# A change to a kernel

A Trainium2 kernel in raw Bass. Each change is traced through the code before it is run; then its result is given, and at the end why.

## The inputs

From the reference program:

~~~python
kernel_name = 'mk_vit_tower_d1_tok_img512_r4_1c4fde'
~~~

The reference program's inputs, by name, type and shape:

~~~text
x: float32 [8, 512, 64, 2]
L0_tok_w1: float32 [64, 8]
L0_tok_w2: float32 [64, 8]
L0_tok_w3: float32 [64, 64]
L0_tok_w4: float32 [64, 8]
L0_tok_w5: float32 [64, 8]
L0_tok_w6: float32 [64, 64]
L0_tok_w7: float32 [64, 8]
L0_tok_w8: float32 [64, 8]
L0_tok_w9: float32 [64, 64]
L0_tok_w10: float32 [64, 8]
L0_tok_w11: float32 [64, 8]
L0_tok_w12: float32 [64, 64]
L0_tok_alpha: float32 [1]
L0_tok_gamma: float32 [1]
L0_attn_norm_g: float32 [128]
L0_attn_norm_b: float32 [128]
L0_attn_W_in: float32 [256, 128]
L0_attn_W_res: float32 [256, 256]
L0_attn_A: float32 [256]
L0_attn_W_B: float32 [256, 128]
L0_attn_w_delta: float32 [128]
L0_attn_b_delta: float32 []
L0_attn_ro_g: float32 [256]
L0_attn_ro_b: float32 [256]
L0_attn_W_ro: float32 [128, 256]
L0_attn_b_ro: float32 [128]
L0_attn_W_gate: float32 [128, 128]
L0_attn_b_gate: float32 [128]
L0_ffn_Wa: float32 [3, 160, 160]
L0_ffn_ba: float32 [3, 160]
L0_ffn_Ws: float32 [3, 160, 160]
L0_ffn_bs: float32 [3, 160]
~~~

## The kernel

This version passes the check below. Parts that the changes do not touch are left out, as marked.

~~~python
from contextlib import ExitStack
import numpy as np
import concourse.bass as bass
from concourse import mybir
F32 = mybir.dt.float32
F16 = mybir.dt.float16
BF16 = mybir.dt.bfloat16
I32 = mybir.dt.int32
ALU = mybir.AluOpType
ACT = mybir.ActivationFunctionType
AX_X = mybir.AxisListType.X
B, L, C = 8, 512, 64
D = C // 8
P = 128
NA = 4
NQ = L // P
NT = NQ * B
H = 256
NH = H // P
# ... lines 20 to 22 left out
AHEAD = 9
# ... lines 24 to 33 left out
REGIONS = 4
# ... lines 35 to 40 left out
def build(nc, x, w_wall, w_mats, w_rows, out):
    ctx = ExitStack()
    with ctx:
# ... lines 44 to 77 left out
        early = ys[:, :, :].rearrange("p n t -> p (n t)")
        x_t = early[:, 0:B * L].rearrange("p (b l) -> p b l", b=B)
        wall_sq = early[:, B * L:B * L + 512]
        rounded = early[:, B * L + 512:B * L + 1024].bitcast(F16).rearrange("p (i l) -> p i l", i=2)
        res_abs = early[:, B * L + 1024:B * L + 1536]
# ... lines 83 to 119 left out
        h_all = sb("h_all", [P, NT, P])
        gate_all = sb("gate_all", [P, NT, P])
        xn = sb("xn", [P, B, 1 + L])
        xd = sb("xd", [P, 2 * P * B])
        z_all = sb("z_all", [P, NT])
# ... lines 125 to 134 left out
        delta = sb("delta", [P, NT])
        sp_tmp = sb("sp_tmp", [P, 3, NT])
# ... lines 137 to 150 left out
        PS = ctx.enter_context(nc.psum_tensor("PS", [P, 8, 512], F32))
        PRE = [PS[:, i, :].rearrange("p (r m t b) -> p r m t b", r=REGIONS, m=NH, b=B) for i in range(2)]
        X = [PS[:, 2 + a, :] for a in range(NA)]
        TURNED16 = X[0].bitcast(F16)[:, 0:P]
        OUT = PS[:, 6, 0:NA * PV].rearrange("p (a w) -> p a w", a=NA)
        SPARE = PS[:, 6, NA * PV:512]
        MISC = PS[:, 7, :]
        SPREAD = MISC[:, 288:292]
        KEPT = MISC[:, 512 - P:512]
# ... lines 160 to 198 left out
        prob_ready = sem("prob_ready")
# ... lines 200 to 219 left out
        xd_ready = sem("xd_ready")
# ... lines 221 to 225 left out
        sigma_ready = sem("sigma_ready")
# ... lines 227 to 243 left out
        gate_scaled = sem("gate_scaled")
        r_diff_ready = sem("r_diff_ready")
        r_blend = sem("r_blend")
        r_base_ready = sem("r_base_ready")
        h2_ready = sem("h2_ready")
        ln_stat_a = sem("ln_stat_a")
        ln_stats = sem("ln_stats")
        ln_var_ready = sem("ln_var_ready")
        ln_pow_ready = sem("ln_pow_ready")
        ln_dev_ready = sem("ln_dev_ready")
        r_out = sem("r_out")
        out_done = sem("out_done")
        halves_moved = sem("halves_moved")
        sigma_third = sem("sigma_third")
        sigma_last = sem("sigma_last")
        sp_first = sem("sp_first")
        ssm_halved = sem("ssm_halved")
        sp_first_ready = sem("sp_first_ready")
        FREE, TWO_FREE, FOUR_FREE, EIGHT_FREE, ROWS_FREE = 1, 2, 4, 8, NH * B
        start_free = (r_dev_ready, ln_stats)
        start_two_free = (ln_dev_ready, readout_scaled, r_gelu, h2_ready)
        def tile_q(j):
            return j // B
        def tiles_at(work, p, newest):
            for lag in range(3):
                j = newest - lag
                if 0 <= j < NT:
                    work(p + STEPS * lag, j)
# ... lines 272 to 277 stand in the diff
        FIRST_READ = FIRST_DECAY + 1
        LAGS = 5
        IN_SCAN = (BODIES - FIRST_READ) * 4
        FULL = NT - B
        SPLIT = NT - B + B // 2
        HALF = P // 2
        THIRD = HALF // 2
        FED_EARLY = STEPS - 4
        assert IN_SCAN == SPLIT
        def h_of(j):
            return h_all[:, j, :] if j < FULL else h_last[:, j - FULL, :]
        def gate_of(j):
            return gate_all[:, j, :] if j < FULL else gate_last[:, j - FULL, :]
        sums_last = [one[:, FULL:NT, :] for one in (h_all, gate_all)]
        def last_quarter(j):
            pair, late = (j - FULL) % (B // 2), (j - FULL) // (B // 2)
            return pair * 2 * P + late * P
        def fed_for(j):
            return (j // 4 if j < FULL else 2 * (NQ - 1) + (j - FULL) // 2 if j < SPLIT else 2 * NQ - 1) * 8 + 8
        def body_readouts(readout, t, i):
            n = (i - FIRST_READ) * 4 + t // 4
            active = range(LAGS) if not isinstance(i, int) else range(min(LAGS, n + 1))
            readout(t % 4, n, (t // 4) % 2, active)
        def rest_of_readouts(readout):
            for n in range(IN_SCAN, NT + LAGS - 1):
                for u in range(4):
                    readout(u, n, n % 2, range(max(0, n - NT + 1), LAGS), alone=True)
        def read_banks(n, e):
# ... lines 306 to 312 left out
        def _(sp):
# ... lines 314 to 317 left out
            sp.wait_ge(h_ready, NT)
            for half in range(2):
                for side in range(2):
                    rows_to, rows_from = (slice(n * HALF, n * HALF + HALF) for n in (side, half))
                    sp.dma_start(h_last[rows_to, half * B // 2:half * B // 2 + B // 2, :],
                                 h_all[rows_from, FULL + side:NT:2, :]).then_inc(halves_moved, 16)
            sp.wait_ge(gate_scaled, NT)
            for half in range(2):
                for side in range(2):
                    rows_to, rows_from = (slice(n * HALF, n * HALF + HALF) for n in (side, half))
                    sp.dma_start(gate_last[rows_to, half * B // 2:half * B // 2 + B // 2, :],
                                 gate_all[rows_from, FULL + side:NT:2, :]).then_inc(halves_moved, 16)
# ... lines 330 to 332 left out
            for j in range(FULL, NT):
# ... lines 334 to 339 left out
            sp.wait_ge(out_done, 16 * (NT + B))
        @block.gpsimd
        def _(pool):
# ... lines 343 to 349 left out
            pool.sem_inc(sigma_ready, ROWS_FREE)
# ... lines 351 to 360 left out
            g.memset(half_col[:, :], 0.5)
            g.memset(exp_up[:, :], SHIFT * float(D) ** -0.5)
            g.memset(minus_one[:, :], -1.0)
            g.memset(xn[:, :, 0:1], 0.0)
            g.memset(keep_row[:, :], KEEP)
            g.memset(r_eps[:, 0:1], H * EPS / LEAK ** 2)
            g.memset(r_eps[:, 1:2], H * EPS)
            g.memset(ro_pair[:, :, P:P + 1], -1.0 / H)
            g.memset(values[:, :, :, C:PV], 1.0).then_inc(const_ready, 1)
            def root(first, last, n):
                pool.wait_ge(sc_step, n)
                g.tensor_tensor(s_two[:, first:last], s_col[:, first:last], minus_half[:, :].to_broadcast([P, last - first]), ALU.pow
                                ).then_inc(sc_root, 1)
            def low_part(j, a):
                pool.wait_ge(prob_ready, j * NA + a + 1)
                if j > 0:
                    pool.wait_ge(pv_done, (j - 1) * NA + a + 1)
                g.tensor_tensor(prob_lo[:, a, :], prob[:, a, :], prob_hi[:, a, :], ALU.subtract).then_inc(prob_lo_ready, 1)
            def norm_root(j):
                pool.wait_ge(stat_ready, j + 1)
                small_j = small[:, j % 2, :]
                g.tensor_tensor(small_j[:, 2:4], small_j[:, 0:2], minus_half[:, :].to_broadcast([P, 2]), ALU.pow).then_inc(norm_ready, 1)
            def gate_scale(j):
                pool.wait_ge(norm_ready, j + 1)
                if j > 1:
                    pool.wait_ge(gate_raw, j - 1)
                small_j = small[:, j % 2, :]
                g.tensor_scalar(small_j[:, 4:5], small_j[:, 0:1], small_j[:, 2:3], small_j[:, 3:4], ALU.mult, ALU.mult
# ... lines 389 to 398 stand in the diff
                pool.wait_ge(mix_made, 1)
                pool.wait_ge(scaled, 2)
                for b in range(B):
                    last = g.tensor_scalar(mix_s[:, b, :], mix[:, :], inv_s[:, b:b + 1], None, ALU.mult)
                last.then_inc(mix_ready, 1)
            root(0, 1, 1)
            pool.wait_ge(rows_loaded, 16)
            g.memset(mix[:, 1:2], 1.0)
            g.memset(mix[:, 3:4], 1.0)
            g.tensor_copy(mix[:, 0:1], alpha_col)
            g.tensor_copy(mix[:, 2:3], gamma_col).then_inc(mix_made, 1)
            root(1, B, 2)
            mixes()
            for j in range(AHEAD - 1):
                for a in range(NA):
                    low_part(j, a)
                norm_root(j)
                gate_scale(j)
            for i in range(FIRST_DECAY):
                for p in range(STEPS):
                    tiles_at(work, p, i + AHEAD)
            def readout(u, n, e, active, alone=False):
                def blend_ends(j):
                    now = h_of(j)
                    if j == FULL:
                        pool.wait_ge(halves_moved, 16 * 8)
                    pool.wait_ge(r_diff_ready, j + 1)
                    g.tensor_tensor(r_diff, r_diff, gate_of(j), ALU.mult
# ... lines 427 to 463 left out
            pool.wait_ge(h_ready, NT)
            pool.wait_ge(gate_scaled, NT)
# ... lines 466 to 473 left out
        def _(act):
# ... lines 475 to 495 left out
                                  ).then_inc(rounded_ready, 1)
            def weights_of(j, a):
                if a == 0:
                    act.wait_ge(turned_ready, j + 1)
                if j > 0:
                    act.wait_ge(prob_lo_ready, (j - 1) * NA + a + 1)
                a_.activation(prob[:, a, :], X[a], ACT.Exp, scale=e_col[:, j % B:j % B + 1], bias=exp_up[:, :])
            def high_part(j, a):
                if j > 0:
                    act.wait_ge(pv_done, (j - 1) * NA + a + 1)
                a_.activation(prob_hi[:, a, :], X[a], ACT.Exp, scale=e_col[:, j % B:j % B + 1], bias=exp_up[:, :]).then_inc(prob_ready, 1)
            def heads(j):
                act.wait_ge(coef_ready, j + 1)
                for k in range(2):
                    last = a_.activation(o_mul[:, k, :], OUT[:, 2 * k, 0:C], ACT.Copy, scale=coef[:, 2 * k:2 * k + 1])
                last.then_inc(o_ready, 1)
            def gate_tanh(j):
                act.wait_ge(gate_raw, j + 1)
                a_.activation(gate_all[:, j, :], gate_pre[:, :], ACT.Tanh, scale=0.5).then_inc(gate_ready, 1)
            def gate_half(j):
                act.wait_ge(gate_ready, j + 1)
                a_.activation(gate_all[:, j, :], gate_all[:, j, :], ACT.Identity, scale=0.5, bias=half_col[:, :]).then_inc(gate_scaled, 1)
            def work(p, j):
                a = of_a(p, 8, 2)
                if a is not None:
                    weights_of(j, a)
                a = of_a(p, 9, 2)
                if a is not None:
# ... lines 524 to 532 stand in the diff
                pre = PRE[t % 2][:, r, :, t // 2, :]
                a_.activation(y16[:, :].rearrange("p (m b) -> p m b", m=NH), pre, ACT.Tanh, scale=back).then_inc(y16_ready, 1)
                a_.activation(ys[:, :, bass.ds(i * STEPS + (1 + t), 1)].rearrange("p (m b) o -> p m (b o)", m=NH), pre,
                              ACT.Tanh, scale=back).then_inc(acted, 1)
                a_.activation(kp[:, :].rearrange("p (m b) -> p m b", m=NH), pre, ACT.Copy, scale=keep_scale
                              ).then_inc(kp_ready, 1)
            for b in range(5):
                square(b)
            evacuate(0, 0)
            evacuate(0, 1)
            for b in range(5, B):
                square(b)
            evacuate(0, 2)
            evacuate(0, 3)
            for j in range(AHEAD - 1):
                weights_of(j, 0)
                weights_of(j, 1)
                high_part(j, 0)
                if j == 0:
                    evacuate(1, 0)
                high_part(j, 1)
                if j == 0:
                    evacuate(1, 1)
                weights_of(j, 2)
                if j + 1 < B:
                    evacuate(j + 1, 2)
                high_part(j, 2)
                weights_of(j, 3)
# ... lines 561 to 569 left out
            for p in range(8, STEPS):
                work(p, AHEAD - 1)
                if p == 13:
                    gate_tanh(AHEAD - 2)
# ... lines 574 to 578 left out
            for i in range(FIRST_DECAY):
                for t in range(STEPS):
                    scan(t, i, i % REGIONS)
                    if t == 5 and i < AHEAD - 1:
# ... lines 583 to 586 left out
                    tiles_at(work, t, i + AHEAD)
# ... lines 588 to 626 left out
            a_.activation(sp_tmp[:, 0, FULL:NT], sp_tmp[:, 0, FULL:NT], ACT.Exp, scale=-1.0).then_inc(sp_ready, 1)
            act.wait_ge(pv_done, NA * NT)
            for t in range(STEPS):
                scan(t, FIRST_DECAY, FIRST_DECAY % REGIONS)
# ... lines 631 to 633 left out
            for i in range(FIRST_READ, BODIES):
                for t in range(STEPS):
                    scan(t, i, i % REGIONS)
# ... lines 637 to 643 left out
        def _(dve):
# ... lines 645 to 660 left out
            def wall_norms():
# ... lines 662 to 668 left out
                seq(v.reduce_max(col_max[:, :], X[0], AX_X))
# ... lines 670 to 681 left out
                    v.tensor_scalar(pick_s[:, k, at], s_col[:, at], pat[:, k:k + 1], None, ALU.mult)
                seq(v.tensor_tensor(s_two[:, at], s_col[:, at], s_col[:, at], ALU.mult))
                v.scalar_tensor_tensor(e_col[:, at], inv_s[:, at], float(D) ** -0.5, inv_s[:, at], ALU.mult, ALU.mult
                                       ).then_inc(scaled, 1)
            def stack(b, k):
                n_ = b * 4 + k
                dve.wait_ge(rounded_ready, n_ + 1)
                if k < 2:
                    out_, exact = (q_stack, k_stack)[k][:, b, :], pick_s[:, k, b:b + 1]
                    v.scalar_tensor_tensor(out_, PS[:, n_ % 2, :], exact, rounded[:, k, :], ALU.mult, ALU.subtract).then_inc(stacked, 1)
                else:
                    vals = values[:, b * NQ + 2 * (k - 2):b * NQ + 2 * (k - 2) + 2, :, :].rearrange("p n a w -> p (n a) w")
                    v.scalar_tensor_tensor(vals[:, :, PV:VW], PS[:, n_ % 2, :].rearrange("p (a c) -> p a c", c=C), s_col[:, b:b + 1],
                                           vals[:, :, 0:C], ALU.mult, ALU.subtract).then_inc(stacked, 1)
            def in_magnitudes():
                seq(v.tensor_scalar(ro_tmp[:, :], in_raw, -1.0, None, ALU.mult))
                seq(v.tensor_tensor(ro_tmp[:, :], ro_tmp[:, :], in_raw, ALU.max))
            def row_bounds():
                v.tensor_tensor(gate_t[:, P:P + 1], cols[:, 0:1], cols[:, 2:3], ALU.mult)
                v.reduce_max(setup[:, 17:18], ro_tmp[:, :], AX_X)
                seq(v.tensor_scalar(setup[:, 20:22], cols[:, 0:2], -1.0, None, ALU.mult))
                seq(v.tensor_tensor(setup[:, 20:22], setup[:, 20:22], cols[:, 0:2], ALU.max))
                v.scalar_tensor_tensor(setup[:, 18:19], setup[:, 20:21], NORM_MAX, setup[:, 21:22], ALU.mult, ALU.add
                                       ).then_inc(bounds_ready, 1)
                v.tensor_tensor(setup[:, 11:12], cols[:, 1:2], cols[:, 2:3], ALU.mult).then_inc(cvec_ready, 1)
            def all_bounds():
                dve.wait_ge(bounds_turned, 1)
# ... lines 709 to 722 stand in the diff
                for m in range(NH):
                    last = v.tensor_scalar(ro_s[:, m, :], ro_raw[:, m, :], ro_g_cols[:, m:m + 1], float(H) ** 0.5, ALU.mult, ALU.mult)
                last.then_inc(ro_scaled, 1)
            def first_states():
                v.memset(y16[:, :], 0.0).then_inc(y16_ready, 1)
                v.memset(y_lo[:, :], 0.0).then_inc(lo_ready, 1)
                v.memset(kp[:, :], 0.0).then_inc(kp_ready, 1)
                v.memset(kp_lo[:, :], 0.0).then_inc(kp_lo_ready, 1)
            def place_keep():
                dve.wait_ge(const_ready, 3)
                v.tensor_copy(KEPT, keep_row[:, :]).then_inc(keep_placed, 1)
            def take_bounds():
                dve.wait_ge(bounds_spread, 1)
                dve.wait_ge(rows_loaded, 16)
                v.tensor_tensor(setup[:, 12:13], SPREAD[:, 3:4], b_delta_col, ALU.add)
                v.tensor_copy(setup[:, 19:22], SPREAD[:, 0:3]).then_inc(bounds_taken, 1)
            def reach_of_sum():
                dve.wait_ge(bounds_taken, 1)
                seq(v.tensor_tensor(setup[:, 22:23], setup[:, 20:21], setup[:, 21:22], ALU.mult))
                seq(v.scalar_tensor_tensor(setup[:, 22:23], setup[:, 22:23], P / H, setup[:, 19:20], ALU.mult, ALU.add))
                seq(v.tensor_scalar(setup[:, 22:23], setup[:, 22:23], 2.0 ** -100, None, ALU.max))
            def powers_of_two():
                seq(v.scalar_tensor_tensor(setup[:, 4:5], setup[:, 22:23], 2.0 ** -12, setup[:, 19:20], ALU.mult, ALU.max))
                for one in (setup[:, 4:5], setup[:, 22:23]):
                    seq(v.tensor_scalar(one.bitcast(I32), one.bitcast(I32), 0x7F800000, None, ALU.bitwise_and))
            def inverse_powers():
                v.reciprocal(setup[:, 5:6], setup[:, 4:5])
# ... lines 750 to 777 left out
            def top_of(j, a):
                dve.wait_ge(scored, j * NA + a + 1)
                v.reduce_max(top[:, a:a + 1], X[a], AX_X).then_inc(top_ready, 1)
# ... lines 781 to 802 left out
            def low_part(j, a):
                dve.wait_ge(prob_ready, j * NA + a + 1)
# ... lines 805 to 836 left out
                b, q = j % B, j // B
                v.tensor_scalar(xn[:, b, 1 + q * P:1 + q * P + P], MISC[:, 0:P], cols[:, 0:1], cols[:, 1:2], ALU.mult, ALU.add).then_inc(xn_ready, 1)
            def difference(j):
                b, q = j % B, j // B
                now, last = (xn[:, b, 1 + q * P - back:1 + q * P - back + P] for back in range(2))
                dst = xd[:, :].rearrange("p (q t b) -> p q t b", q=2, b=B)
                dve.wait_ge(xn_ready, j + 1)
                v.scalar_tensor_tensor(dst[:, q % 2, :, b], last, -KEEP, now, ALU.mult, ALU.add).then_inc(xd_ready, 1)
            def gate_in(j):
                dve.wait_ge(gated, j + 1)
                dve.wait_ge(gscale_ready, j + 1)
                if j > 0:
                    dve.wait_ge(gate_ready, j)
                v.tensor_copy(z_all[:, j:j + 1], MISC[:, P:P + 1])
                v.scalar_tensor_tensor(gate_pre[:, :], MISC[:, 0:P], small[:, j % 2, 4:5], b_gate_row, ALU.mult, ALU.add
                                       ).then_inc(gate_raw, 1)
            def work(p, j):
                a = of_a(p, 1, 1)
                if a is not None:
                    top_of(j, a)
                if p == 5:
                    shift(j)
                    shift_rest(j)
                if p == 21:
                    sums_inverse(j)
                    coefficients(j)
                if p == 6:
                    queries(j)
# ... lines 865 to 880 stand in the diff
                n = i * STEPS + (t + 1)
                dve.wait_ge(acted, n)
                v.tensor_tensor(y_lo[:, :], ys[:, :, bass.ds(i * STEPS + (1 + t), 1)].rearrange("p n o -> p (n o)"), y16[:, :],
                                ALU.subtract).then_inc(lo_ready, 1)
                dve.wait_ge(kp_ready, n + 1)
                if i < FIRST_DECAY:
                    v.tensor_tensor(kp_lo[:, :].rearrange("p (m b) -> p m b", m=NH), kp[:, :].rearrange("p (m b) -> p m b", m=NH), kp_hi,
                                    ALU.subtract).then_inc(kp_lo_ready, 1)
                else:
                    v.scalar_tensor_tensor(kp_lo[:, :].rearrange("p (m b) -> p m b", m=NH), PRE[t % 2][:, r, :, t // 2, :], setup[:, 24:25],
                                           kp_hi, ALU.mult, ALU.subtract
                                           ).then_inc(kp_lo_ready, 1)
            def softplus_step(k, cols, step, exp_ready):
                z, small_exp, ratio, square, series = z_all[:, cols], sp_tmp[:, 0, cols], sp_tmp[:, 0, cols], sp_tmp[:, 1, cols], sp_tmp[:, 2, cols]
                if k == 4:
                    dve.wait_ge(exp_ready, 1)
                elif k > 0:
                    dve.wait_ge(step, 1 if k == 2 else 2 if k == 3 else k)
                if k == 0:
                    one = v.tensor_scalar(z, z, setup[:, 12:13], None, ALU.add)
                elif k == 1:
                    one = v.tensor_scalar(square, z, -1.0, None, ALU.mult)
                elif k == 2:
                    one = v.tensor_scalar(delta[:, cols], z, 0.0, None, ALU.max)
                elif k == 3:
                    one = v.tensor_tensor(small_exp, z, square, ALU.max)
                elif k == 4:
                    one = v.tensor_scalar(square, small_exp, 2.0, None, ALU.add)
                elif k == 5:
                    one = v.reciprocal(square, square)
                elif k == 6:
                    one = v.tensor_tensor(ratio, small_exp, square, ALU.mult)
                elif k == 7:
                    one = v.tensor_tensor(square, ratio, ratio, ALU.mult)
                elif k == 8:
                    one = v.tensor_scalar(series, square, 1.0 / 15, None, ALU.mult)
                elif k < 15:
                    one = v.scalar_tensor_tensor(series, series, 1.0 / (2 * (15 - k) + 1), square, ALU.add, ALU.mult)
                elif k == 15:
                    one = v.scalar_tensor_tensor(series, series, 1.0, ratio, ALU.add, ALU.mult)
                else:
                    one = v.scalar_tensor_tensor(delta[:, cols], series, 2.0, delta[:, cols], ALU.mult, ALU.add)
                one.then_inc(step, 1)
            def softplus_first(t, i):
                def steps(first, last):
                    for k in range(first, last):
                        softplus_step(k, slice(0, FULL), sp_first, sp_first_ready)
                if (t, i) == (5, 16):
# ... lines 929 to 935 stand in the diff
                    for k in range(first, last):
                        softplus_step(k, slice(FULL, NT), sp_step, sp_ready)
                if (t, i) == (14, FIRST_DECAY - 1):
                    dve.wait_ge(gate_raw, NT)
                    steps(0, 4)
                if (t, i) == (15, FIRST_DECAY - 1):
                    steps(4, 7)
                if i == FIRST_DECAY and t < 3:
                    steps(7 + 3 * t, 10 + 3 * t)
                if (t, i) == (3, FIRST_DECAY):
                    steps(16, 17)
            def sigma_row(m, j, at, size, done, keep=keep_row):
                col = tile_q(j) * P + at
                row = ys[:, bass.ds(m * B + j % B, 1), bass.ds(col + 1, size)].rearrange("p o n -> p (o n)")
                v.tensor_tensor_scan(row, keep[:, 0:size], row, ys[:, bass.ds(m * B + j % B, 1), bass.ds(col, 1)]
                                     .rearrange("p o n -> p (o n)"), ALU.mult, ALU.add).then_inc(done, 1)
            def sigma(t, i):
                def rows_of(j, m, keep):
# ... lines 954 to 961 stand in the diff
                if FIRST_READ <= i < FIRST_READ + 5 and t in late:
                    n = 1 + 3 * (i - FIRST_READ) + late.index(t)
                    rows_of(STEPS + n // NH, n % NH, keep_row)
                if i == BODIES - 4 and t == 7:
                    dve.wait_ge(halves_moved, 16 * 8)
                if i in (BODIES - 4, BODIES - 3) and t in (7, 14):
                    half(2 * (i - BODIES + 4) + (t - 7) // 7)
                if i == BODIES - 2 and t % 4 > 1:
                    half(4 + t // 4 * 2 + t % 4 - 2)
                if i == BODIES - 1 and t in (2, 3, 6, 7):
                    half(12 + (2, 3, 6, 7).index(t))
                if i == BODIES - 1 and t in (0, 1, 4, 5):
                    third((0, 1, 4, 5).index(t))
                if i == BODIES - 1 and t >= 8:
                    third(4 + t - 8)
                    if t >= 12:
                        third(t)
            def last_sums(n, at, size, done):
                m, b = n % NH, n // NH
                dst = sums_last[m].rearrange("p (h k) (s n) -> p h k s n", h=2, s=2)[:, :, b // 2, b % 2, :]
                raw = ys[:, m * B + b, L - P:1 + L]
                first = raw[:, 0:1] if at == 0 else dst[:, (at - 1) // HALF, (at - 1) % HALF:(at - 1) % HALF + 1]
                v.tensor_tensor_scan(dst[:, at // HALF, at % HALF:at % HALF + size], keep_row[:, 0:size], raw[:, 1 + at:1 + at + size], first,
                                     ALU.mult, ALU.add).then_inc(done, 1)
            def half(n):
                dve.wait_ge(sigma_ready, (FULL - B + n // NH) * NH + NH + ROWS_FREE)
                last_sums(n, 0, HALF, sigma_half)
# ... lines 989 to 1014 left out
            for j in range(AHEAD - 1):
# ... lines 1016 to 1060 left out
            hat(AHEAD - 2)
            hat_copy(AHEAD - 2)
            normed(AHEAD - 2)
            difference(AHEAD - 2)
            readout_weights()
            gate_in(AHEAD - 2)
            for a in range(NA - 1):
                low_part(AHEAD - 1, a)
            for i in range(FIRST_DECAY):
                for t in range(STEPS):
                    scan(t, i, i % REGIONS)
                    sigma(t, i)
                    input_rows(t, i)
                    tiles_at(work, t, i + AHEAD)
# ... lines 1075 to 1087 left out
            def feed(s, c):
                if s > 0:
                    recur(s - 1, c)
                elif not (isinstance(c, int) and c == 0):
# ... lines 1092 to 1114 left out
            def blend(j, e):
# ... lines 1116 to 1121 left out
                dve.wait_ge(gate_scaled, NT)
# ... lines 1123 to 1150 left out
            dve.wait_ge(pv_done, NA * NT)
            v.memset(ssm[:, :, 0, :].rearrange("p m (b n) -> p m b n", b=B)[:, :, :, P - 1:P], 0.0).then_inc(ssm_zeroed, 1)
            dve.wait_ge(ssm_zeroed, 1)
            for t in range(STEPS):
                scan(t, FIRST_DECAY, FIRST_DECAY % REGIONS)
                sigma(t, FIRST_DECAY)
                softplus(t, FIRST_DECAY)
# ... lines 1158 to 1160 left out
            for i in range(FIRST_READ, BODIES):
                for t in range(STEPS):
                    scan(t, i, i % REGIONS)
# ... lines 1164 to 1172 left out
                    elif t % 2 == 1 and f < 8 * 2 * NQ:
# ... lines 1174 to 1177 left out
        def _(pe):
# ... lines 1179 to 1214 left out
            def score(j, a):
# ... lines 1216 to 1218 left out
                if j > 0:
                    pe.wait_ge(prob_ready, (j - 1) * NA + a + 1)
                t_.matmul(X[a], q_stack[rows(a), b, q * P:q * P + P], k_stack[rows(a), b, :], start=True, stop=True
# ... lines 1222 to 1225 left out
            def turn_scores(j):
                b = j % B
                pe.wait_ge(q_ready, j + 1)
                for k in range(NQ):
                    for a in range(NA):
                        last = t_.matmul(X[a][:, k * P:k * P + P], k_stack[rows(a), b, k * P:k * P + P], q_tile[rows(a), :],
                                         start=k == 0, stop=k == NQ - 1, skip_group_check=True)
                last.then_inc(turned_ready, 1)
            def weigh_high(j, a):
                b = j % B
                pe.wait_ge(prob_ready, j * NA + a + 1)
                if j > 0 and a == 0:
                    pe.wait_ge(h_ready, j)
                if j < B:
                    pe.wait_ge(stacked, b * 4 + 4)
                for k in range(NQ):
                    lhs, vals = prob_hi[:, a, k * P:k * P + P], values[:, b * NQ + k, a, :]
                    t_.matmul(OUT[:, a, :], lhs, vals[:, 0:PV], start=a == 0 and k == 0, stop=False, skip_group_check=True)
                    t_.matmul(OUT[:, a, 0:C], lhs, vals[:, PV:VW], start=False, stop=False, skip_group_check=True)
            def weigh_low(j, a):
                b = j % B
                pe.wait_ge(prob_lo_ready, j * NA + a + 1)
                for k in range(NQ):
                    last = t_.matmul(OUT[:, a, :], prob_lo[:, a, k * P:k * P + P], values[:, b * NQ + k, a, 0:PV], start=False,
                                     stop=a == NA - 1 and k == NQ - 1, skip_group_check=True)
                last.then_inc(pv_done, 1)
            def turn_hat(j):
# ... lines 1253 to 1259 stand in the diff
            def gate(j):
                pe.wait_ge(hat_copied, j + 1)
                pe.wait_ge(xn_ready, j + 1)
                t_.matmul(MISC[:, 0:P + 1], x_hat_t[:, :], gate_t, start=True, stop=True).then_inc(gated, 1)
            def work(p, j):
                if p == 1:
                    for a in range(NA):
                        score(j, a)
                if p == 6:
                    turn_shift(j)
# ... lines 1270 to 1283 stand in the diff
                dst = PRE[t % 2][:, r, :, t // 2, :]
                def spread_out(wts, st):
                    for k in range(NH):
                        for m in range(NH):
                            t_.matmul(dst[:, m, :], wts[:, k, m * P:m * P + P], st[:, k * B:k * B + B], start=False, stop=False,
                                      skip_group_check=True)
                pe.wait_ge(y16_ready, n)
                spread_out(res_hi, y16)
                spread_out(res_lo, y16)
                pe.wait_ge(kp_ready, n)
                t_.matmul(dst, carry_id_top[:, :], kp_hi, start=False, stop=False,
                          skip_group_check=True)
                pe.wait_ge(lo_ready, n)
                spread_out(res_hi, y_lo)
                pe.wait_ge(kp_lo_ready, n)
                t_.matmul(dst, carry_id[:, :], kp_lo[:, :].rearrange("p (m b) -> p m b", m=NH), start=False, stop=True,
                          skip_group_check=True).then_inc(pre_ready, 1)
            def fill(m, par, i, r, regions=2):
                src = xd[:, :].rearrange("p (i t two b) -> p i two t b", i=2 * B, two=2, b=B)
                first = i % (2 * B)
                t_.matmul(PRE[par][:, r:r + regions, m, :, :], in_t[:, m * P:m * P + P], src[:, first:first + regions, par, :, :],
                          start=r == 0 and m == 0, stop=True, skip_group_check=True)
            def fills(t, i, r):
                if r == REGIONS - 1 and t == 15 and i < BODIES - 1:
                    fill(0, 0, i + 1, 0, 1)
                    fill(1, 0, i + 1, 0, 1)
                elif r < 2 and t in (4, 5, 8, 9):
                    fill((t - 4) // 4, (t - 1) % 2, i + 1, r + 1, 1 + r)
            def scan_body(t, i, r):
                scan(t, i, r)
                if r == 0 and t == 0:
                    fill(0, 1, i, 0, 1)
                    fill(1, 1, i, 0, 1)
                fills(t, i, r)
            def turn_bounds():
                pe.wait_ge(bounds_ready, 1)
                t_.matmul(X[1][0:3, 0:P], setup[:, 16:19], ident[:, :], start=True, stop=True).then_inc(bounds_turned, 1)
            def spread_bounds():
                pe.wait_ge(amax_ready, 1)
                pe.wait_ge(cvec_ready, 1)
                t_.matmul(SPREAD[:, 0:3], ones[0:3, :], bound_diag[0:3, :], start=True, stop=True, skip_group_check=True)
                t_.matmul(SPREAD[:, 3:4], ones[:, :], setup[:, 11:12], start=False, stop=True, skip_group_check=True
                          ).then_inc(bounds_spread, 1)
            def pad(at, size):
                t_.matmul(at[:, 0:size], ident16[:, :], ballast[:, 0:size], start=False, stop=True, skip_group_check=True)
            def pads(t, i):
# ... lines 1330 to 1344 stand in the diff
                            pad(X[1], 500)
                elif t in (8, 9, 10):
                    if early:
                        pe.wait_ge(h_ready, j)
                        for n in range(2 if fill_at else 4):
                            pad(SPARE, 245)
# ... lines 1351 to 1356 stand in the diff
                    pad(X[0], 430)
            pe.wait_ge(const_ready, 2)
            pe.wait_ge(ballast_ready, 1)
            for n in range(7):
                keep_clock(X[2])
            pe.wait_ge(walls_squared, 1)
            t_.matmul(X[0], ones[:, :], wall_sq, start=True, stop=True).then_inc(walls_summed, 1)
            sum_energy(0, 1, 0)
            project(0, 0)
            project(0, 1)
            for n in range(4):
                keep_clock(X[2])
            turn_bounds()
            for n in range(4):
                keep_clock(X[2])
            score(0, 0)
            spread_bounds()
            for a in range(1, NA):
                score(0, a)
            project(0, 2)
            pe.wait_ge(keep_placed, 1)
            sum_energy(1, B, 1)
            project(0, 3)
            pe.wait_ge(const_ready, 3)
            turn_shift(0)
            for j in range(AHEAD - 1):
                turn_scores(j)
                if j == 0:
# ... lines 1385 to 1392 left out
                if j == AHEAD - 2:
# ... lines 1394 to 1418 left out
                weigh_high(j, 3)
                if j + 2 < B:
                    project(j + 2, 1)
                else:
                    clock_bank(1, 4)
                weigh_low(j, 3)
                turn_shift(j + 1)
                if j > 0:
                    pe.wait_ge(gate_raw, j)
                    for n in range(2):
                        keep_clock(MISC, 256)
            turn_scores(AHEAD - 1)
            for n in range(4):
                keep_clock(PS[:, 1, :])
            turn_hat(AHEAD - 2)
            for n in range(3):
                keep_clock(PS[:, 1, :])
            weigh_high(AHEAD - 1, 0)
            gate(AHEAD - 2)
            for n in range(4):
                keep_clock(PS[:, 1, :])
            weigh_high(AHEAD - 1, 1)
            for n in range(4):
                keep_clock(PS[:, 1, :])
            weigh_high(AHEAD - 1, 2)
            pe.wait_ge(wt_ready, 2)
            pe.wait_ge(xd_ready, B)
            fill(0, 0, 0, 0, 1)
            fill(1, 0, 0, 0, 1)
            for i in range(FIRST_DECAY):
                for t in range(STEPS):
                    if t == 15 and i % REGIONS == REGIONS - 1:
                        pe.wait_ge(xd_ready, min(i + AHEAD, NT))
                    scan_body(t, i, i % REGIONS)
                    pads(t, i)
                    tiles_at(work, t, i + AHEAD)
            def feed(s, c):
                m, k = s // 4, s % 4
                pe.wait_ge(ssm_done, c * 8 + (s - 1) + EIGHT_FREE)
                t_.matmul(PS[:, 6 + s % 2, 0:P], b_t[:, m * P:m * P + P],
                          xn[:, (c % 2) * 4 + k, 1 + half_q(c) * P:1 + half_q(c) * P + P],
                          start=True, stop=True).then_inc(ssm_fed, 1)
            def spread_delta(n):
                c = n // 4
                if c >= 4:
                    pe.wait_ge(decayed, 2 * (c - 4) + 2)
                dst = PS[:, 2 + c % 4, (n % 4) * P:(n % 4) * P + P]
                if n >= FULL:
                    dst = PS[:, 2 + c % 4, :].rearrange("p (k h s n) -> p k h s n", h=2, s=2, n=HALF)[:, n % 4 // 2, :, n % 2, :]
                t_.matmul(dst, delta[:, n:n + 1].to_broadcast([P, P]), ident[:, :],
                          start=True, stop=True).then_inc(spread, 1)
            def read_one(r, m, j, e):
                bank = PS[:, read_banks(j, e) + r, :]
                if j < FULL:
                    src = ys[:, m * B + j % B, 1 + (j // B) * P:1 + (j // B) * P + P] if r == 0 else ssm[:, m, j // B + 1, (j % B) * P:(j % B) * P + P]
                else:
                    at = last_quarter(j)
                    src = sums_last[m][:, j - FULL, :] if r == 0 else ssm[:, m, NQ, at:at + P]
                if m == 0:
                    t_.transpose(bank[:, 0:P], src, ident[:, :])
                one = t_.matmul(bank[:, NH * P:NH * P + P + 1], src, ro_pair[:, m, :], start=m == 0, stop=m == NH - 1, skip_group_check=True)
                if m == 1:
                    one = t_.transpose(bank[:, P:2 * P], src, ident[:, :])
                one.then_inc(read_piece, 1)
            def readout(u, n, e, active, alone=False):
                if 1 in active and u == 0:
                    read_one(1, 1, n - 1, 1 - e)
                if 0 in active and u == 1:
                    if n < FULL:
                        pe.wait_ge(sigma_ready, NH * n + NH + ROWS_FREE)
                    elif n < SPLIT:
# ... lines 1490 to 1492 left out
                    if alone and n == IN_SCAN:
                        pe.wait_ge(ssm_done, NT * NH + EIGHT_FREE)
                    elif alone and n == IN_SCAN + 1:
# ... lines 1496 to 1508 left out
            pe.wait_ge(pv_done, NA * NT)
# ... lines 1510 to 1512 left out
            for t in range(STEPS):
                scan_body(t, FIRST_DECAY, FIRST_DECAY % REGIONS)
# ... lines 1515 to 1520 left out
            for i in range(FIRST_READ, BODIES):
                for t in range(STEPS):
                    scan_body(t, i, i % REGIONS)
# ... lines 1524 to 1567 left out
~~~

## The check

Each version is built for the chip and then run in the instruction-level simulator with its race detector on. The run must end, and the outputs must be finite and agree with the reference within bounds. A version can fail by a data race, a semaphore race, a deadlock, NaN or inf, wrong values, a read of memory that it has not written, or a refusal by the build. The simulator fills memory that was never written with NaN and refuses most reads of bytes that still belong to an earlier tile. The race detector takes semaphore waits and drains, with what follows from them, as order. Queue order serves between TensorE's matmuls and transposes, except in the row-tile case below; on another engine it does not order a compute instruction's write after an earlier compute instruction's read, whatever the distance. It also counts as data races, when nothing orders them, two engines on one PSUM bank and 32-partition quadrant, reads included; two matmuls from different row tiles of one tiling mode into one bank and quadrant; and two Pool instructions in which different Q7 cores both read or both write the same 16 partitions, the cores being counted from each operand's start partition. A wait on an engine's compute instruction covers its earlier compute instructions. Most reads of SBUF or PSUM bytes last written under another tensor's name are refused, padding included.

## Change 1, to the kernel above

~~~diff
--- before.py
+++ after.py
@@ -272,6 +272,10 @@
         def of_a(p, first, step):
             a = (p - first) // step
             return a if 0 <= a < NA and p == first + a * step else None
+        def hat_slot(p, j):
+            return p if j < NT - 1 else p - 1
+        def over_border(j):
+            return j >= AHEAD and (j - AHEAD) % REGIONS == REGIONS - 1
         def half_q(c):
             return c // 2
         FIRST_DECAY = NT - AHEAD + 1
@@ -389,10 +393,10 @@
                                 ).then_inc(gscale_ready, 1)
             def work(p, j):
                 i = j + p // STEPS - AHEAD
-                if p == 24:
+                if p == hat_slot(25, j):
                     pool.wait_ge(lo_ready, i * STEPS + p % STEPS + 2)
                     norm_root(j)
-                if p == 27:
+                if p == hat_slot(28, j):
                     pool.wait_ge(lo_ready, i * STEPS + p % STEPS + 2)
                     gate_scale(j)
             def mixes():
@@ -524,9 +528,9 @@
                     high_part(j, a)
                 if p == 22:
                     heads(j)
-                if p == (30 if j == NT - 1 else 32) and j >= AHEAD - 1:
+                if p == (30 if j == NT - 1 else 33) and j >= AHEAD - 1:
                     gate_tanh(j)
-                if p == (31 if j == NT - 1 else 35) and j >= AHEAD - 1:
+                if p == (31 if j == NT - 1 else 36) and j >= AHEAD - 1:
                     gate_half(j)
             def scan(t, i, r):
                 act.wait_ge(pre_ready, i * STEPS + (t + 1))
@@ -709,14 +713,14 @@
                 seq(v.reduce_max(bound_max[0:3, :], X[1][0:3, 0:P], AX_X))
                 v.tensor_scalar(bound_diag[0:3, :], ident[0:3, 0:3], bound_max[0:3, :], None, ALU.mult).then_inc(amax_ready, 1)
             def input_rows(t, i):
-                if (t, i) == (8, 0):
+                if (t, i) == (9, 0):
                     v.tensor_scalar(inv_a[:, :], a_row, 1e-8, None, ALU.add).then_inc(inv_a_step, 1)
                 for n in range(4):
-                    if (t, i) == ((15, 0), (8, 1), (15, 1), (8, 2))[n]:
+                    if (t, i) == ((6, 1), (9, 1), (6, 2), (9, 2))[n]:
                         dve.wait_ge(inv_a_step, 1)
                         quarter = inv_a[:, n * C:n * C + C]
                         v.reciprocal(quarter, quarter).then_inc(inv_a_step, 1)
-                if (t, i) == (15, 2):
+                if (t, i) == (6, 3):
                     dve.wait_ge(inv_a_step, 5)
                     v.scalar_tensor_tensor(b_t[:, :], b_raw, -1.0, inv_a[:, :], ALU.mult, ALU.mult).then_inc(b_t_ready, 1)
             def readout_gains():
@@ -865,16 +869,16 @@
                 a = of_a(p, 10, 2)
                 if a is not None:
                     low_part(j, a)
-                if p == 22:
+                if p == hat_slot(23, j):
                     head_sums(j)
-                if p == 23:
+                if p == hat_slot(24, j):
                     moments(j)
-                if p == 25:
+                if p == (27 if j < NT - 1 else 25):
                     hat(j)
-                if p == 27:
+                if p == (29 if j < NT - 1 else 27):
                     hat_copy(j)
                     normed(j)
-                if p == 29:
+                if p == (31 if j < NT - 1 else 29):
                     difference(j)
                     gate_in(j)
             def scan(t, i, r):
@@ -929,7 +933,7 @@
                     dve.wait_ge(gate_raw, FULL)
                 if t == 5 and 16 <= i < 22:
                     steps(3 * (i - 16), 3 * (i - 16) + 1)
-                if t == 9 and 16 <= i < 22:
+                if t == 11 and 16 <= i < 22:
                     steps(3 * (i - 16) + 1, min(17, 3 * (i - 16) + 3))
             def softplus(t, i):
                 def steps(first, last):
@@ -954,8 +958,8 @@
                     if m == 0:
                         dve.wait_ge(sigma_ready, (j - B) * NH + NH + ROWS_FREE)
                     sigma_row(m, j, 0, P, sigma_ready, keep)
-                if B <= i < FIRST_DECAY and t in (8, 15):
-                    rows_of(i - B, (8, 15).index(t), KEPT)
+                if B <= i < FIRST_DECAY and t in (6, 9):
+                    rows_of(i - B, (6, 9).index(t), KEPT)
                 late = (2, 6, 10)
                 if i == FIRST_DECAY and t == 1:
                     rows_of(STEPS, 0, keep_row)
@@ -1253,7 +1257,7 @@
                 pe.wait_ge(hat_ready, j + 1)
                 pe.wait_ge(keep_placed, 1)
                 if j >= AHEAD + B - 1:
-                    pe.wait_ge(sigma_ready, (j - AHEAD - B + 1) * NH + 1 + ROWS_FREE)
+                    pe.wait_ge(sigma_ready, (j - AHEAD - B + 1) * NH + NH + ROWS_FREE)
                 if j > 0:
                     pe.wait_ge(gate_raw, j)
                 t_.transpose(MISC[:, 0:P], x_hat[:, :], ident[:, :]).then_inc(hat_turned, 1)
@@ -1270,14 +1274,14 @@
                 if p == 7:
                     turn_scores(j)
                 for a in range(NA):
-                    if p == (12, 14, 15, 18)[a]:
+                    if p == ((11, 13, 18, 18) if over_border(j) else (11, 13, 15, 18))[a]:
                         weigh_high(j, a)
                 for a in range(NA):
-                    if p == (16, 16, 19, 19)[a]:
+                    if p == ((17, 19, 19, 20) if over_border(j) else (16, 16, 19, 19))[a]:
                         weigh_low(j, a)
-                if p == 27:
+                if p == hat_slot(28, j):
                     turn_hat(j)
-                if p == 29:
+                if p == hat_slot(30, j):
                     gate(j)
             def scan(t, i, r):
                 n = i * STEPS + (t + 1)
@@ -1330,15 +1334,11 @@
                 j = i + AHEAD
                 tile, early, fill_at = j < NT, j <= NT, i % REGIONS < 2 and t in (4, 5, 8, 9)
                 if t in (0, 2, 3):
-                    if early and (t > 0 or i % REGIONS > 0):
+                    if early and (t == 3 or i % REGIONS > 0):
                         pad(SPARE, 240)
                         pad(SPARE, 220)
-                elif t == 1:
-                    if early:
-                        pe.wait_ge(prob_ready, j * NA)
-                        pad(X[0], 360)
                 elif t in (4, 5, 6, 7):
-                    if tile:
+                    if tile and (t > 4 or i % REGIONS > 0):
                         pe.wait_ge(top_ready, j * NA + 2)
                         pad(X[1], 440)
                         if t == 6 or t < 6 and not fill_at:
@@ -1351,6 +1351,9 @@
                 elif tile and (t < 15 or i % REGIONS < REGIONS - 1):
                     pe.wait_ge(prob_ready, j * NA + 1)
                     pad(X[0], 440)
+                if t == 1 and early and not tile:
+                    pe.wait_ge(prob_ready, j * NA)
+                    pad(X[0], 360)
                 if early and not tile and (4 <= t <= 7 or t >= 11):
                     pe.wait_ge(prob_ready, NT * NA)
                     pad(X[0], 430)
~~~

### Trace

1. The hunks in order.
   - Helpers `hat_slot` and `over_border` are added.
   - Pool: `norm_root` moves 24→25 and `gate_scale` 27→28 (old slots for tile 31); both touch `small` and wait on `lo_ready`.
   - ACT: `gate_tanh` 32→33, `gate_half` 35→36, touching `gate_all`, `gate_ready` and `gate_scaled`.
   - DVE `input_rows`: new (t, i) slots for `inv_a` and `b_t`.
   - DVE work: `head_sums` 22→23, `moments` 23→24, `hat` 25→27, `hat_copy`/`normed` 27→29, `difference`/`gate_in` 29→31.
   - `softplus_first`: t 9→11.
   - `sigma`: KEPT rows (bank 7) move from t 8, 15 to 6, 9.
   - PE `turn_hat`: the `sigma_ready` count grows by NH-1 = 1.
   - PE work: new `weigh_high`/`weigh_low` slots (bank 6), `turn_hat` 27→28, `gate` 29→30.
   - PE `pads`: conditions change, the `elif t == 1` branch is removed, and a t == 1 block for `early and not tile` is appended after the chain (banks 2, 3, 6; waits on `prob_ready`, `top_ready`, `h_ready`).

2. Numbers. NT = 4*8 = 32, AHEAD = 9, FIRST_DECAY = 24. The STEPS line is left out, but the tests on t up to 15 and the slots above 31 fit 16 steps. `tiles_at(work, t, i + AHEAD)` gives tile i+9 slot t, tile i+8 slot t+16 and tile i+7 slot t+32. In body 0, tile 9 is at slots 0 to 15 and tile 8 at 16 to 31.

3. Pool and DVE slots: can Pool and DVE block each other? For tile 8, `moments` is at slot 24 (t = 8) and Pool's `norm_root` at slot 25 with i = 8+1-9 = 0. It waits `lo_ready` >= 0+9+2 = 11. `first_states` gives 1 and the scans t = 0..9 give 10, total 11, so DVE supplies this before `hat` at t = 11. `gate_scale` at 28 needs `lo_ready` 14, met by scan t = 12, before `gate_in` at t = 15. For tile 31 the slots are 24 and 27 on Pool against DVE 23, 25, 27 and 29, again in order. No cycle arises there.

4. ACT gate slots. Tile 30 has slot 33 in body 23, t = 1, and slot 36 at t = 4. Tile 31 uses slots 30 and 31 in body 23, t = 14 and 15. `gate_in(30)` was issued at slot 31 of body 22, so `gate_tanh(30)` finds its source. No tile loses its call, because body 23 still contains slots 33 and 36 for tile 30.

5. Bank 7: can `turn_hat` write while DVE reads KEPT? In body i, `turn_hat` handles j = i+8 at t = 12. For i >= 8 its wait is (i-8)*2 + 2 + ROWS_FREE. DVE issues the two rows of body i at t = 6 and 9, reaching exactly (i-8+1)*2 + ROWS_FREE. Both reads have therefore completed first, and the raised count is reachable. The next body's row at t = 6 follows `gate_in`, which waited on `gated` for this tile. For tile 31 in body 23, `turn_hat` is at t = 11, still after t = 9. This place closes on the `sigma_ready` wait and on `dve.wait_ge(gated, j + 1)`.

6. `input_rows` makes 1 increment at (9, 0), then four at (6, 1), (9, 1), (6, 2), (9, 2), reaching 5, and (6, 3) waits for 5. The last write precedes that read in the DVE order, and the wait covers it. `softplus_first` keeps its step sequence, with t = 5 before t = 11 in each body.

7. PE weights. Plain tiles use high 11, 13, 15, 18 and low 16, 16, 19, 19. Border tiles, for example tile 12 (12-9 = 3), use high 11, 13, 18, 18 and low 17, 19, 19, 20. ACT's `high_part` is at 9, 11, 13, 15 and DVE's `low_part` at 10, 12, 14, 16, each earlier than its consumer. High(0) with start=True comes first in every order, and low(3), with stop, comes last at 19 or 20, before DVE's slot 21. High(0) waits `h_ready` for the previous tile, so bank 6 is free.

8. The pad chain, t by t. After the change its branches are `if t in (0, 2, 3)`, `elif t in (4, 5, 6, 7)`, `elif t in (8, 9, 10)`, and then `elif tile and (t < 15 or i % REGIONS < REGIONS - 1)`. The hunk line numbers 1330-1344 and 1351-1356, with the six context lines between, account for every line of the chain, so none is hidden. Which branch does t = 1 take now that `elif t == 1` is gone? It is in none of the three tuples. With `tile` true, `t < 15` holds, so it takes the last `elif`. That branch runs `pe.wait_ge(prob_ready, j * NA + 1)` and `pad(X[0], 440)`. The old t = 1 branch waited only for `j * NA`. The new block after the chain requires `not tile` and neither prevents nor replaces this wait.

9. First trip: i = 0, t = 1. j = 9 and tile = 9 < 32 is true. PE runs `scan_body(1, 0, 0)`, then `pads(1, 0)`, then `tiles_at`. In `pads` it waits for `prob_ready` >= 9*4+1 = 37. Who makes increment 37? Only ACT's `high_part` increments this semaphore, one per (tile, a). Tiles 0 to 8 give 9*4 = 36, which includes tile 8's slots 8 to 15 in ACT's prologue. Number 37 is `high_part(9, 0)`.

10. Can ACT reach `high_part(9, 0)` while PE stands there? It lies at slot 9 of body 0, after ACT's scan t = 9. That scan waits `pre_ready` >= 0*16+10 = 10. PE has issued only the scans t = 0 and 1, so the count stops at 2, and ACT stops at its scan t = 2, waiting for 3. Separately, `weights_of(9, 0)` at slot 8 waits `turned_ready` >= 10, which comes from PE's `turn_scores(9)` at slot 7. PE's `score(9, a)` at slot 1 also stands behind this pad. Both paths lead back to the blocked PE instruction.

11. Other trips. A middle body, i = 10, would wait for 19*4+1 = 77 at t = 1 with at most 76 available, and the last tile body, i = 22, for 125 with at most 124. Body 23 has j = 32, is not a tile, and uses the new block with `prob_ready` >= 128, which is reachable. The other pad edits are harmless: t = 2 and t = 4 with i % 4 == 0 only skip, and t = 3 SPARE still precedes the last low weights.

12. Weighing. The slots, bank 7 and bank 6 close on their waits. The fall-through of t = 1 into the last `elif` puts a wait for tile 9's probabilities ahead of tile 9's own scores. It is met in body 0 on every schedule, and no race is seen before it. The forecast is that PE, ACT and then the other engines stop for ever.

Verdict before the run: it deadlocks (chance of passing: 2 in 100).

### Result

The version deadlocked.

~~~text
DeadlockException: Deadlock detected!
simulate(): machine quiescent with 64 timeline(s) still parked — deadlock:
  core 0 I-10710: parked on SemWait { wait: SyncWait { sync_type: semaphore, id: 146, ant_name: Some("prob_ready"), wait_mode: sem_ge_imm, wait_value: Some(37), wait_reg: None }, receive_overhead_ns: 29 }
  core 0 I-10
~~~

## Trying a fix

Steps 8 to 10 found it: the message's `prob_ready` value 37 is step 9's wait; the message is cut after that. Only the last `elif` needs narrowing. A second cycle, missed there: moving `difference` to slot 31 starves the `xd_ready` wait before `scan_body` at t = 15.

~~~diff
--- before.py
+++ after.py
@@ -879,6 +879,7 @@
                     hat_copy(j)
                     normed(j)
+                if p == (30 if j < NT - 1 else 29):
+                    difference(j)
                 if p == (31 if j < NT - 1 else 29):
-                    difference(j)
                     gate_in(j)
             def scan(t, i, r):
@@ -1349,5 +1350,5 @@
                         for n in range(2 if fill_at else 4):
                             pad(SPARE, 245)
-                elif tile and (t < 15 or i % REGIONS < REGIONS - 1):
+                elif tile and t > 10 and (t < 15 or i % REGIONS < REGIONS - 1):
                     pe.wait_ge(prob_ready, j * NA + 1)
                     pad(X[0], 440)
~~~

With `t > 10`, t = 1 waits for nothing while tiles remain. In body 3, PE needs `xd_ready` 12 before scan 15, while slot 31 put `difference(11)` behind DVE's scan 15. Slot 30 supplies it after scan 14; `normed` at slot 29 has already given `xn_ready`, and `gate_in` keeps slot 31. The same holds in bodies 7, 11, 15 and 19. The remaining risk is a hazard in left-out lines around the moved slots, likely small. Chance of passing: 85 in 100.

The patched version passed the check.

The patched version ended and passed, though it was not run on a chip. The run confirms that both hunks together remove the deadlock; neither was run alone, so the second cycle rests on the code. The patch cures the fault. It gives up one slot of the delay of `difference`, 30 in place of 31. The `xd_ready` wait stays ahead of PE's scan and in bodies 3, 11 and 19 asks for tiles of a quarter that the next fills do not read.

## Why change 1 failed

A branch of an `elif` chain also shields its index from the branches below it. The old `elif t == 1` did so, and its wait asked only for the previous tile's probabilities.

The second fault was hidden and not run on its own. A wait placed ahead of a step's scan can be met only by work that needs no part of that scan. Before the change `difference` stood at slot 29, that is t = 13, two steps ahead of the `xd_ready` wait at t = 15. The second rule, on a wait placed ahead of a step's scan, comes from the code's waits and the in-order streams of the engines.

A chip would hang too: the Trainium skill's page on debugging hangs lists unsatisfiable semaphore waits as a cause.

The trace in hindsight. The forecast before the run was right. Steps 8 to 10 decided it, and the message confirms the 37.

Step 12 is false in "The slots, bank 7 and bank 6 close on their waits": the `difference` slot does not close. No step tested `pe.wait_ge(xd_ready, min(i + AHEAD, NT))`, though step 1 listed the move 29→31.

Step 7 leans on `h_ready`, whose increments are left out. The first result stops in body 0 and settles nothing about steps 5 to 7; the patched version keeps the slots they treat, and it passed.

To carry over. When a branch is removed from an `elif` chain, run its old index through the branches that remain and count the wait it now meets. When a producer moves to a later slot, compare that slot with every consumer's wait, including waits placed ahead of the same step's scan.
